# A change to a kernel

A Trainium2 kernel in raw Bass. Each change is traced through the code before it is run; then its result is given, and at the end why.

## The inputs

From the reference program:

~~~python
kernel_name = 'mk_flamingo_gated_d1_seqx_r4_2a80f2'
~~~

The reference program's inputs, by name, type and shape:

~~~text
x: float32 [4, 512, 512]
itok_BxS_13_99985: int32 [4, 512]
ctx_2048: float32 [4, 512, 512]
g_xattn: float32 [1]
g_ffn: float32 [1]
L0_ffn_gate_w: float32 [2048, 512]
L0_ffn_gate_b: float32 [2048]
L0_ffn_val_w: float32 [2048, 512]
L0_ffn_val_b: float32 [2048]
L0_ffn_out_w: float32 [512, 2048]
L0_ffn_out_b: float32 [512]
~~~

## The kernel

This version passes the check below. Parts that the changes do not touch are left out, as marked.

~~~python
import concourse.bass as bass
from concourse import mybir
from contextlib import ExitStack
def gated_block(nc, x, token_ids, ctx_w, g_xattn, g_ffn, gate_w, gate_b, val_w, val_b, out_w, out_b, out):
    f32, f16, bf16 = mybir.dt.float32, mybir.dt.float16, mybir.dt.bfloat16
    i32, u32 = mybir.dt.int32, mybir.dt.uint32
    ALU, ACT, AX = mybir.AluOpType, mybir.ActivationFunctionType, mybir.AxisListType
    P = 128
    B, S, D = x.shape
    N = B * S
    E = ctx_w.shape[0]
    KD = D // P
    H = gate_w.shape[1] // KD
    TILES = N // P
    UNITS = TILES + E - 1
    COLS = N // P
    PER_EXPERT = 25000 // E
    HC = H // D
    G = H // P
    EPS = 1e-5
    MAGIC = 12582912.0
    H_SCALE, W_SCALE, GU_SCALE = 64.0, 256.0, 4.0
    QMAX = 127.0
    CEIL = MAGIC * P
    OFF = 2 * N
    XG, XT, XS = 6, 8, 3
    MEAN, RSTD, TOKEN, ROW = D, D + 1, D + 2, D + 3
    XR = 11
    EARLY = 8
    BOTH = range(EARLY, EARLY + E - 1)
    GAMMA_SLOT = (5, 10, 14)
    PAIRS = 3 * G // 2
    SUMMED = (0, 0, 2, 5, 8, 11, 13, 14, 15, 16, 18, 20, 21, 21, 21, 21, 21, 21, 21)
    ROUNDED = (0, 0, 0, 0, 0, 0, 2, 4, 6, 8, 8, 9, 10, 12, 14, 16, 20, 24, 24, 24, 24)
    SIGNED = (0, 0, 0, 0, 0, 0, 0, 2, 4, 6, 8, 8, 9, 10, 12, 14, 16, 17, 18)
    DVE_SUM = 11
    ACT_SUMS = SUMMED[-1]
    EARLY_SLOT = 15
    WARM = 20
    HOT_POOL = 8
    COPIED = (1, 2, 4, 3, 5, 6)
    PIECES = E * KD // 2
    LOW_DVE = (E - 1) * KD // 2
    x_rows = x.rearrange("b s d -> (b s) d")
    out_rows = out.rearrange("b s d -> (b s) d")
    tok_v = token_ids.rearrange("b (q c) -> (b q) c", c=COLS)
    x1_low = nc.dram_tensor("x1_low", (EARLY * P, ROW), f32, kind="Internal").ap()
    x1_high = nc.dram_tensor("x1_high", (N - EARLY * P, ROW), f32, kind="Internal").ap()
    ctx = ExitStack()
    with ctx:
        def sb(name, shape, dt):
            return ctx.enter_context(nc.sbuf_tensor(name, shape, dt))
        def sem(name):
            return ctx.enter_context(nc.semaphore(name))
# ... lines 55 to 58 left out
        w_hi, w_lo = (w_both[:, i * E * KD * D // 2:(i + 1) * E * KD * D // 2].bitcast(f16).rearrange("p (n d) -> p n d", d=D)
                      for i in range(2))
# ... lines 61 to 65 left out
        guT_hi, guT_lo = turned[:, 2, :], turned[:, 3, :]
# ... lines 67 to 117 left out
        def areas_of(region):
            at = 0
            def area(n, dt=f32):
                nonlocal at
                v = region[:, at:at + n]
                at += n
                assert at <= region.shape[1]
                return v if dt == f32 else v.bitcast(dt)
            return area
        area = areas_of(raw_flat[:, 0:2 * G * D])
        xq = area(D)
        xi = area(D // 2, bf16)
        xiT = area(D, bf16).rearrange("p (b k m) -> p b k m", b=2, m=P)
        sc = area(16 * TILES).rearrange("p (t k) -> p t k", k=16)
        x1_in = area(XR * ROW).rearrange("p (b d) -> p b d", b=XR)
        x_frees = 6
        bias_g, bias_v, bias_o = area(H), area(H), area(D)
        g_sb = area(2 * 2 * D).rearrange("p (b d) -> p b d", b=2)
        v_sb = area(2 * 2 * D).rearrange("p (b d) -> p b d", b=2)
        y_out = xg[:, 4:6, :]
        area = areas_of(w_both[:, :])
        z = area(2 * H).rearrange("p (b d) -> p b d", b=2)
        zq = area(H)
        zi = area(H // 2, bf16)
        ziT = xg[:, 0:4, :].rearrange("p a b -> p (a b)").bitcast(bf16).rearrange("p (b h m) -> p b h m", b=2, m=P)
        banks = ctx.enter_context(nc.psum_tensor("banks", [P, 8, D], f32))
        bank = [banks[:, i, :] for i in range(8)]
        hT_ps, a_ps, guT_ps, y_ps = bank[0:4]
        small = bank[6]
        prefix_ps = small[:, 0:(COLS + 1) * E]
        perm_ps = small[:, 128:128 + UNITS]
        gam_ps = bank[7]
        def a_of(j):
            return bank[7] if isinstance(j, int) and j == 1 else a_ps
        def hT_of(j):
            return hTs[isinstance(j, int) and j == 1]
        w_pair = [banks[:, 4:6, :], banks[:, 2:4, :], banks[:, 6:8, :], banks[:, 4:6, :],
# ... lines 155 to 157 left out
        def o_of(t):
            return {TILES - 3: bank[5], TILES - 2: bank[2], TILES - 1: bank[3]}.get(t, o_ps)
# ... lines 160 to 163 left out
        mask_made, prefix_done, hot_made, perm_done = sem("mask_made"), sem("prefix_done"), sem("hot_made"), sem("perm_done")
        places_read, rows_named, hot_pool = sem("places_read"), sem("rows_named"), sem("hot_pool")
# ... lines 166 to 177 left out
        h_made, hT_done, hThi_made, hTlo_made = sem("h_made"), sem("hT_done"), sem("hThi_made"), sem("hTlo_made")
        a_done, silu_made, gu_made = sem("a_done"), sem("silu_made"), sem("gu_made")
        guT_done, guThi_made, guTlo_made = sem("guT_done"), sem("guThi_made"), sem("guTlo_made")
        y_done, x1_made = sem("y_done"), sem("x1_made")
# ... lines 182 to 184 left out
        x1_loaded = [sem(f"x1_loaded{n}") for n in range(XT)]
        xn_made, x_step, xs_made, xq_made, xi_made, x_turned = (
            sem("xn_made"), sem("x_step"), sem("xs_made"), sem("xq_made"), sem("xi_made"), sem("x_turned"))
        g_done, v_done, g_made, v_made, s_made, z_made, z_last = (
            sem("g_done"), sem("v_done"), sem("g_made"), sem("v_made"), sem("s_made"), sem("z_made"), sem("z_last"))
        zmax_made, z_step, zs_made, zq_made, zi_made, z_turned, z_read = (
            sem("zmax_made"), sem("z_step"), sem("zs_made"), *([sem(f"{name}{half}") for half in range(2)] for name in (
                "zq_made", "zi_made", "z_turned", "z_read")))
        xs2_made, zs2_made, outgam_made, bias_scaled = sem("xs2_made"), sem("zs2_made"), sem("outgam_made"), sem("bias_scaled")
        shift_step, shifts = sem("shift_step"), sem("shifts")
        o_done, o_made, biased, stored = sem("o_done"), sem("o_made"), sem("biased"), [sem("stored0"), sem("stored1")]
        block = ctx.enter_context(nc.Block())
        def flat(ap):
            return ap.rearrange("p a b -> p (a b)")
        @block.sync
        def _(sp):
            sp.dma_start(tok[:, :], tok_v).then_inc(tok_loaded, 16)
            for e in range(E):
                sp.dma_start(flat(raw[:, 2 * G + KD * e:2 * G + KD * (e + 1), :]), ctx_w[e, :, :]).then_inc(ctx_loaded[e], 16)
# ... lines 204 to 217 left out
            def stored_units(count):
                for n in range(XS):
                    sp.wait_ge(scattered[n], 16 * ((count + XS - 1 - n) // XS))
            def load_rows(t):
                if t >= XR:
                    sp.wait_ge(stored[(t - XR) % 2], 16 * ((t - XR) // 2 + 1))
                rows = x1_low[t * P:(t + 1) * P, :] if t < EARLY else x1_high[(t - EARLY) * P:(t - EARLY + 1) * P, :]
                sp.dma_start(x1_in[:, t % XR, :], rows).then_inc(x1_loaded[t % XT], 16)
            def turn_x(t):
                sp.wait_ge(xi_made, t + 1)
                if t >= 2:
                    sp.wait_ge(v_done, 2 * (t - 1))
                sp.dma_start_transpose(xiT[:, t % 2, :, :], xi).then_inc(x_turned, 16)
            def turn_z(t, half):
                sp.wait_ge(zi_made[half], t + 1)
                if t == 0:
                    sp.wait_ge(x1_made, UNITS)
                if t >= 2:
                    sp.wait_ge(z_read[half], t - 1)
                sp.dma_start_transpose(ziT[:, t % 2, half * G // 2:(half + 1) * G // 2, :],
                                       zi[:, half * H // 2:(half + 1) * H // 2]).then_inc(z_turned[half], 16)
            sp.wait_ge(signed, x_frees)
            stored_units(EARLY)
            sp.wait_ge(low_scattered, 16 * len(BOTH))
            for t in range(EARLY):
                load_rows(t)
            sp.wait_ge(signed, G)
            sp.dma_start(bias_g, gate_b.partition_broadcast(P)).then_inc(bias_loaded, 16)
            sp.dma_start(bias_v, val_b.partition_broadcast(P)).then_inc(bias_loaded, 16)
            sp.dma_start(bias_o, out_b.partition_broadcast(P)).then_inc(bias_loaded, 16)
            turn_x(0)
            turn_x(1)
            stored_units(UNITS)
            for t in range(EARLY, XR):
                load_rows(t)
            for t in range(TILES):
                if t >= 1:
                    turn_z(t - 1, 0)
                    turn_z(t - 1, 1)
                if t + 2 < TILES:
                    turn_x(t + 2)
                if t >= 4 and t + 7 < TILES:
                    load_rows(t + 7)
            turn_z(TILES - 1, 1)
            turn_z(TILES - 1, 0)
            for n in range(2):
                sp.wait_ge(stored[n], 16 * TILES // 2)
        @block.gpsimd
        def _(pool):
            nc.gpsimd.memset(one[:, :], 1.0).then_inc(consts32, 1)
            nc.gpsimd.memset(mask[:, COLS, :], 0.0).then_inc(consts16, 1)
            nc.gpsimd.memset(ones16[:, :], 1.0).then_inc(consts16, 1)
            nc.gpsimd.memset(before16[:, :], 1.0).then_inc(consts_made, 1)
# ... lines 271 to 277 left out
            for ap, pattern, first, step in ((iota_unit, [[P, UNITS]], 0, 0), (iota_id, [[1, COLS]], 1, COLS),
                                             (iota_place, [[P, UNITS]], 0, 1), (iota_col, [[1, P]], 0, 0)):
                nc.gpsimd.iota(ap, pattern=pattern, base=first, channel_multiplier=step,
                               allow_small_or_imprecise_dtypes=True).then_inc(consts32, 1)
            for ap, value in ((halves[:, 0, :], -0.5), (halves[:, 1, :], EPS),
                              (magic[:, 0:1], MAGIC), (magic[:, 1:2], -MAGIC), (ones32[:, :], 1.0)):
# ... lines 284 to 286 left out
            def gather(j):
                if j >= XG:
                    pool.wait_ge(x1_made, j - XG + 1)
                nc.gpsimd.indirect_dma_start(
                    out=xg[:, j % XG, :], out_offset=None, in_=x_rows,
                    in_offset=bass.IndirectOffsetOnAxis(ap=gather_at[:, j:j + 1], axis=0)).then_inc(gathered[j % XG], 16)
            def scatter_to(j, rows, high, scattered_to):
                nc.gpsimd.indirect_dma_start(
                    out=rows, out_offset=bass.IndirectOffsetOnAxis(ap=scatter_at[:, high, j:j + 1], axis=0),
                    in_=x1_sb[:, j % XS, :], in_offset=None, bounds_check=rows.shape[0] - 1, oob_is_err=False,
                ).then_inc(scattered_to, 16)
# ... lines 298 to 311 left out
            def rstd_of(var, to, eps, minus_half, eps_const, made):
                nc.gpsimd.tensor_tensor(eps, var, eps_const, ALU.add).then_inc(eps_added, 1)
                eps_adds[0] += 1
                pool.wait_ge(eps_added, eps_adds[0])
                nc.gpsimd.tensor_tensor(to, eps, minus_half, ALU.pow).then_inc(made, 1)
            def unit_rstd(j):
                pool.wait_ge(unit_aggr, j + 1)
                if j >= 2:
                    pool.wait_ge(h_made, j - 1)
                n = j % 2
                rstd_of(mean_var[:, n, 1:2], rstd[:, n:n + 1], var_eps[:, 0, n:n + 1], halves[:, 0, 0:1], halves[:, 1, 0:1], rstd_made)
            rstds = [0]
            def tile_rstd(t):
                pool.wait_ge(x1_loaded[t % XT], 16 * (t // XT + 1))
                of = x1_in[:, t % XR, RSTD:RSTD + 1]
                rstd_of(of, of, var_eps[:, 1, 0:1], halves[:, 0, 0:1], halves[:, 1, 0:1], tile_rstds)
                rstds[0] += 1
                pool.wait_ge(tile_rstds, rstds[0])
                mean = x1_in[:, t % XR, MEAN:MEAN + 1]
                nc.gpsimd.tensor_scalar(mean, mean, of, -1.0, ALU.mult, ALU.mult).then_inc(shifts, 1)
            def first_rstds(count):
                for t in range(count):
                    pool.wait_ge(x1_loaded[t % XT], 16 * (t // XT + 1))
                of, mean = x1_in[:, 0:count, RSTD], x1_in[:, 0:count, MEAN]
                rstd_of(of, of, var_eps[:, 1, 0:count], halves[:, 0, 0:count], halves[:, 1, 0:count], tile_rstds)
                rstds[0] += 1
                pool.wait_ge(tile_rstds, rstds[0])
                nc.gpsimd.tensor_tensor(mean, mean, of, ALU.mult).then_inc(shift_step, 1)
                pool.wait_ge(shift_step, 1)
                nc.gpsimd.tensor_scalar(mean, mean, one[:, 0:1], -1.0, ALU.mult, ALU.mult).then_inc(shifts, count)
            def w_low(p):
                pool.wait_ge(w_scaled, p - LOW_DVE + 1)
                nc.gpsimd.tensor_tensor(flat(w_lo[:, 2 * p:2 * p + 2, :]), flat(raw[:, 2 * G + 2 * p:2 * G + 2 * p + 2, :]),
                                        flat(w_hi[:, 2 * p:2 * p + 2, :]), ALU.subtract).then_inc(wlo_pool, 1)
            def name(j):
                if j >= XS:
                    pool.wait_ge(scattered[j % XS], 16 * (j // XS))
                if j - XS in BOTH:
                    pool.wait_ge(low_scattered, 16 * (j - XS - EARLY + 1))
                nc.gpsimd.tensor_copy(x1_sb[:, j % XS, TOKEN:ROW].bitcast(u32), gather_at[:, j:j + 1]).then_inc(named, 1)
            def round_pair(p):
                m = p // (G // 2)
                if p % (G // 2) == 0:
                    pool.wait_ge(gam_made, m + 1)
                    for q in range(4):
                        pool.wait_ge(raw_loaded[4 * m + q], 16)
                w = flat(raw[:, 2 * p:2 * p + 2, :])
                nc.gpsimd.tensor_scalar(w, w, inv_gam[:, m:m + 1], magic[:, 0:1], ALU.mult, ALU.add).then_inc(rounded, 1)
            def z_pair(t, c, width=2 * D):
                pool.wait_ge(s_made, 2 * t + c + 1)
                pool.wait_ge(v_made, 2 * t + c + 1)
                nc.gpsimd.tensor_tensor(z[:, t % 2, 2 * D * c:2 * D * c + width], g_sb[:, c, 0:width],
                                        v_sb[:, c, 0:width], ALU.mult).then_inc(z_made, 1)
            pool.wait_ge(consts32, 10)
            pool.wait_ge(rows_named, 1)
            for c in range(HOT_POOL):
                nc.gpsimd.tensor_scalar(row_hot[:, c, :], iota_col, row_f[:, c:c + 1], None, ALU.is_equal).then_inc(hot_pool, 1)
            pool.wait_ge(gather_ready, 1)
            for j in range(3):
                gather(j)
            unit_rstd(0)
            gather(3)
            unit_rstd(1)
            unit_rstd(2)
            for j in range(UNITS + 2):
# ... lines 377 to 380 left out
                if j == UNITS + 1:
                    pool.wait_ge(y_done, UNITS)
                    z_pair(0, 0)
                if j + 4 < UNITS:
# ... lines 385 to 400 left out
            def unshift_z(t):
                pool.wait_ge(zq_made[1], t + 1)
                if t >= 1:
                    pool.wait_ge(z_turned[1], 16 * t)
                nc.gpsimd.tensor_scalar(zi[:, H // 2:H], zq[:, H // 2:H], magic[:, 1:2], one[:, 0:1],
                                        ALU.add, ALU.mult).then_inc(zi_made[1], 1)
            def add_bias(t):
                pool.wait_ge(xn_made, t + 1)
                v = x1_in[:, t % XR, 0:D]
                nc.gpsimd.tensor_tensor(v, v, bias_o, ALU.add).then_inc(biased, 1)
            def store(t):
                pool.wait_ge(o_made, t + 1)
                row_at = x1_in[:, t % XR, TOKEN:ROW].bitcast(u32)
                nc.gpsimd.indirect_dma_start(
                    out=out_rows, out_offset=bass.IndirectOffsetOnAxis(ap=row_at, axis=0),
                    in_=y_out[:, t % 2, :], in_offset=None).then_inc(stored[t % 2], 16)
            for t in range(TILES):
                if t >= 2:
# ... lines 419 to 436 left out
        def _(pe):
            pe.wait_ge(consts16, 3)
            pe.wait_ge(mask_made, 1)
            mask_flat = flat(mask[:, :, :])
            nc.tensor.matmul(prefix_ps, before16[:, :], mask_flat, start=True, stop=False)
            for s in range(1, COLS + 1):
                last = nc.tensor.matmul(prefix_ps[:, s * E:], ones16[:, :], mask_flat[:, 0:(COLS + 1 - s) * E],
                                        start=False, stop=(s == COLS))
            last.then_inc(prefix_done, 1)
            pe.wait_ge(unit_hot_made, 1)
            for c in range(COLS):
                if c < HOT_POOL:
                    pe.wait_ge(hot_pool, c + 1)
                else:
                    pe.wait_ge(hot_made, c - HOT_POOL + 1)
                last = nc.tensor.matmul(perm_ps, row_hot[:, c, :], unit_hot[:, 1, c, :],
                                        start=(c == 0), stop=(c == COLS - 1))
            last.then_inc(perm_done, 1)
            pe.wait_ge(whi_made, 1)
            for i in range(WARM):
                nc.tensor.matmul(a_ps, w_hi[:, 0, 0:P], w_hi[:, 1, :], start=True, stop=True)
            def turn_h(j):
                pe.wait_ge(h_made, j + 1)
                for k in range(KD):
                    last = nc.tensor.transpose(hT_ps[:, k * P:(k + 1) * P], h_sb[:, k * P:(k + 1) * P], ident32[:, :])
                last.then_inc(hT_done, 1)
            def expert_of(j):
                return pe.value_load(expert_row[0:1, bass.ds(j, 1)], min_val=0, max_val=(E - 1) * KD)
            def product(acc, hi, lo, e4, experts=None, between=None):
                if experts is not None:
                    pe.wait_ge(whi_made, experts * KD // 2)
                for i, (a, w) in enumerate(((hi, w_hi), (lo, w_hi), (hi, w_lo))):
                    if i == 2 and experts is not None:
                        pe.wait_ge(wlo_made, min(experts * KD // 2, LOW_DVE))
                        if experts == E:
                            pe.wait_ge(wlo_pool, PIECES - LOW_DVE)
                    if i == 1 and between is not None:
                        between()
                    for k in range(KD):
                        last = nc.tensor.matmul(acc[:, :], a[:, k * P:(k + 1) * P], flat(w[:, bass.ds(e4 + k, 1), :]),
                                                start=(k == 0 and i == 0), stop=(k == KD - 1 and i == 2))
                return last
            def turn_gu(j):
                pe.wait_ge(gu_made, j + 1)
                for k in range(KD):
                    last = nc.tensor.transpose(guT_ps[:, k * P:(k + 1) * P], gu_sb[:, k * P:(k + 1) * P], ident32[:, :])
                last.then_inc(guT_done, 1)
            def sum_gamma(m):
                pe.wait_ge(abs_summed, min(G // 2 * (m + 1), ACT_SUMS))
                if m == 2:
                    pe.wait_ge(abs_summed_dve, PAIRS - ACT_SUMS)
                pe.wait_ge(consts32, 10)
                if m:
                    pe.wait_ge(gam_made, m)
                of = slice(G // 2 * m, G // 2 * (m + 1))
                nc.tensor.matmul(gam_ps[:, of], ones32[:, :], abs_sum[:, of], start=True, stop=True).then_inc(gam_done, 1)
            def slot(j, before=True, unit=True, after=True, gamma=None, between=None):
                first = isinstance(j, int) and j == 1
                if first:
                    pe.wait_ge(wlo_made, 3)
                if before and not first:
                    turn_gu(j - 1)
                if unit:
                    e4 = expert_of(j)
                    pe.wait_ge(hTlo_made, j + 1)
                    product(a_of(j), *hT_of(j), e4, j + 1 if isinstance(j, int) and j < E else None, between).then_inc(a_done, 1)
                if gamma is not None:
                    sum_gamma(gamma)
                if first:
                    turn_gu(j - 1)
                if after:
                    turn_h(j + 1)
                if before:
                    e4 = expert_of(j - 1)
                    pe.wait_ge(guTlo_made, j)
                    if not (isinstance(j, int) and j == 1):
                        pe.wait_ge(x1_made, j - 1)
                    product(y_ps, guT_hi, guT_lo, e4).then_inc(y_done, 1)
            turn_h(0)
            pe.wait_ge(experts_ready, 1)
            def turn_second():
                pe.wait_ge(hTlo_made, 1)
                turn_h(1)
            slot(0, before=False, after=False, between=turn_second)
            for j in range(1, GAMMA_SLOT[2] + 1):
                slot(j, gamma=GAMMA_SLOT.index(j) if j in GAMMA_SLOT else None)
            with pe.Fori(GAMMA_SLOT[2] + 1, UNITS - 1) as j:
                slot(j)
            slot(UNITS - 1, after=False)
            def gate(t, n, c, pair, start=False):
                if not start:
                    pe.wait_ge(v_made, n - 1)
                for b in range(2):
                    for k in range(KD):
                        last = nc.tensor.matmul(ring[pair][:, b, :], flat(xiT[:, bass.ds(t % 2, 1), k, :]),
                                                tern[:, k * HC + 2 * c + b, :], start=(k == 0), stop=(k == KD - 1))
                last.then_inc(g_done, 1)
            def val(t, n, c, pair, start=False):
                if not start:
                    pe.wait_ge(g_made, n)
                for b in range(2):
                    for k in range(KD):
                        last = nc.tensor.matmul(ring[pair][:, b, :], flat(xiT[:, bass.ds(t % 2, 1), k, :]),
                                                tern[:, G + k * HC + 2 * c + b, :], start=(k == 0), stop=(k == KD - 1))
                last.then_inc(v_done, 1)
            def down(t, half, start=False, to=o_ps, order=(0, 1)):
                pe.wait_ge(z_turned[half], 16 * (t + 1))
                if half == order[0] and to is o_ps:
                    if start:
                        pe.wait_ge(signed, PAIRS)
                    else:
                        pe.wait_ge(o_made, t)
                for k in range(half * G // 2, (half + 1) * G // 2):
                    last = nc.tensor.matmul(to, flat(ziT[:, bass.ds(t % 2, 1), k, :]), tern[:, 2 * G + k, :],
                                            start=(k == order[0] * G // 2), stop=(k == (order[1] + 1) * G // 2 - 1))
                last.then_inc(z_read[half], 1)
            def ffn_slot(t, third, downs=True, start_down=False):
                pe.wait_ge(x_turned, 16 * (t + 1))
                gate(t, 2 * t, 0, third)
                val(t, 2 * t, 0, (third + 1) % 3)
                if downs:
                    down(t - 3, 0, start_down)
                gate(t, 2 * t + 1, 1, (third + 2) % 3)
                val(t, 2 * t + 1, 1, third)
                if downs:
                    down(t - 3, 1)
            turn_gu(UNITS - 1)
            pe.wait_ge(x_turned, 16)
            pe.wait_ge(signed, G)
            gate(0, 0, 0, 0, start=True)
            val(0, 0, 0, 1, start=True)
            e4 = expert_of(UNITS - 1)
            pe.wait_ge(guTlo_made, UNITS)
            pe.wait_ge(x1_made, UNITS - 1)
            product(y_ps, guT_hi, guT_lo, e4).then_inc(y_done, 1)
            pe.wait_ge(g_made, 1)
            gate(0, 1, 1, 0, start=True)
            pe.wait_ge(v_made, 1)
            val(0, 1, 1, 1, start=True)
            pe.wait_ge(x1_made, UNITS)
            ffn_slot(1, 2, downs=False)
            ffn_slot(2, 0, downs=False)
            ffn_slot(3, 1, start_down=True)
            with pe.Fori(0, 3) as r:
# ... lines 581 to 596 left out
        def _(act):
            act.wait_ge(consts32, 1)
            nc.scalar.activation(tanh_g[:, 0:1], one[:, :], ACT.Silu).then_inc(silu_first, 1)
            def w_high(p):
                if p % 2 == 0:
                    act.wait_ge(ctx_loaded[p // 2], 16)
                nc.scalar.activation(flat(w_hi[:, 2 * p:2 * p + 2, :]), flat(raw[:, 2 * G + 2 * p:2 * G + 2 * p + 2, :]),
                                     ACT.Copy, scale=W_SCALE).then_inc(whi_made, 1)
            def w_copy(p):
                if p == 2:
                    act.wait_ge(places_read, 1)
                elif p == 5:
                    act.wait_ge(gu_made, 2)
                elif p == 3 or p == 4:
                    act.wait_ge(wlo_made, 1 if p == 3 else 4)
                nc.scalar.activation(flat(w_pair[p]), flat(raw[:, 2 * G + 2 * p:2 * G + 2 * p + 2, :]),
                                     ACT.Copy, scale=W_SCALE).then_inc(w_copied, 1)
            def w_scale(p):
                act.wait_ge(whi_made, p + 1)
                w = flat(raw[:, 2 * G + 2 * p:2 * G + 2 * p + 2, :])
                nc.scalar.activation(w, w, ACT.Copy, scale=W_SCALE).then_inc(w_scaled, 1)
# ... lines 618 to 629 left out
            def h_hi(j):
                act.wait_ge(hT_done, j + 1)
                nc.scalar.activation(hT_of(j)[0], hT_ps[:, :], ACT.Copy, scale=H_SCALE).then_inc(hThi_made, 1)
            def silu(j):
                act.wait_ge(a_done, j + 1)
                nc.scalar.activation(gu_sb[:, :], a_of(j)[:, :], ACT.Silu, scale=1 / (H_SCALE * W_SCALE)).then_inc(silu_made, 1)
            def gu_hi(j):
                act.wait_ge(guT_done, j + 1)
                nc.scalar.activation(guT_hi, guT_ps[:, :], ACT.Copy, scale=GU_SCALE).then_inc(guThi_made, 1)
            def sum_abs(p):
                act.wait_ge(raw_loaded[p // 2], 16)
                if p:
                    act.wait_ge(abs_summed, p)
                if p == G:
                    act.wait_ge(high_ready, 1)
                nc.scalar.activation(flat(tern[:, 2 * p:2 * p + 2, :]), flat(raw[:, 2 * p:2 * p + 2, :]), ACT.Abs,
                                     accum_out=abs_sum[:, p:p + 1]).then_inc(abs_summed, 1)
            def sign_pair(p):
                act.wait_ge(rounded, p + 1)
                nc.scalar.activation(flat(tern[:, bass.ds(2 * p, 2), :]), flat(raw[:, bass.ds(2 * p, 2), :]), ACT.Sign,
                                     bias=magic[:, 1:2]).then_inc(signed, 1)
# ... lines 651 to 655 left out
            def slot(j):
# ... lines 657 to 682 left out
                for p in signs[first_sign:]:
                    sign_pair(p)
            def x_round(t):
                act.wait_ge(xs_made, t + 1)
                if not (isinstance(t, int) and t == 0):
                    act.wait_ge(xi_made, t)
                nc.scalar.activation(xq, xn, ACT.Identity, scale=flat(sc[:, bass.ds(t, 1), 2:3]),
                                     bias=magic[:, 0:1]).then_inc(xq_made, 1)
            def x_unshift(t):
                act.wait_ge(xq_made, t + 1)
                if not (isinstance(t, int) and t == 0):
                    act.wait_ge(x_turned, 16 * t)
                nc.scalar.activation(xi, xq, ACT.Identity, bias=magic[:, 1:2]).then_inc(xi_made, 1)
            def z_round(t, half, start=False):
                act.wait_ge(zs_made, t + 1)
                if not start:
                    act.wait_ge(zi_made[half], t)
                a, b = half * H // 2, (half + 1) * H // 2
                nc.scalar.activation(zq[:, a:b], flat(z[:, bass.ds(t % 2, 1), a:b]), ACT.Identity,
                                     scale=flat(sc[:, bass.ds(t, 1), 12:13]), bias=magic[:, 0:1]).then_inc(zq_made[half], 1)
            def norm(t):
                act.wait_ge(shifts, t + 1)
                if not (isinstance(t, int) and t == 0):
                    act.wait_ge(xq_made, t)
                of = flat(x1_in[:, bass.ds(t % XR, 1), :])
                nc.scalar.activation(xn, of[:, 0:D], ACT.Identity, scale=of[:, RSTD:RSTD + 1],
                                     bias=of[:, MEAN:MEAN + 1]).then_inc(xn_made, 1)
            def unshift_z(t, start=False):
                act.wait_ge(zq_made[0], t + 1)
                if not start:
                    act.wait_ge(z_turned[0], 16 * t)
                nc.scalar.activation(zi[:, 0:H // 2], zq[:, 0:H // 2], ACT.Identity, bias=magic[:, 1:2]).then_inc(zi_made[0], 1)
            def silu_gate(t, c):
                act.wait_ge(g_made, 2 * t + c + 1)
                nc.scalar.activation(g_sb[:, c, :], g_sb[:, c, :], ACT.Silu).then_inc(s_made, 1)
            def ffn_slot(t, before=True, start=False, after=True, ahead=True, last=False):
                silu_gate(t, 0)
                if start:
                    for p in range(PAIRS - 3, PAIRS):
                        sign_pair(p)
                if before:
                    z_round(t - 1, 0, start)
                    if last:
                        silu_gate(t, 1)
                    unshift_z(t - 1, start)
                    z_round(t - 1, 1, start)
                if not last:
                    silu_gate(t, 1)
                if after:
                    x_round(t + 2)
                    x_unshift(t + 2)
                if ahead:
                    norm(t + 3)
            for j in range(UNITS):
                slot(j)
            gu_hi(UNITS - 1)
            silu_gate(0, 0)
            x_round(2)
            x_unshift(2)
            norm(3)
            silu_gate(0, 1)
            for p in range(SIGNED[-1], PAIRS - 3):
                sign_pair(p)
            act.wait_ge(y_done, UNITS)
            ffn_slot(1, start=True)
            with act.Fori(2, TILES - 3) as t:
                ffn_slot(t)
            ffn_slot(TILES - 3, ahead=False)
            ffn_slot(TILES - 2, after=False, ahead=False)
            ffn_slot(TILES - 1, after=False, ahead=False, last=True)
            z_round(TILES - 1, 0)
        @block.vector
        def _(dve):
            steps = [0]
            def then(ins):
                steps[0] += 1
                ins.then_inc(route_step, 1)
                dve.wait_ge(route_step, steps[0])
# ... lines 761 to 767 left out
            for k in range(1, E - 1):
                v.tensor_tensor(mask[:, 0:COLS, k], ge[:, k - 1, :], ge[:, k, :], ALU.subtract)
            v.tensor_copy(mask[:, 0:COLS, E - 1], ge[:, E - 2, :]).then_inc(mask_made, 1)
            v.memset(base[:, 0:1], 0.0)
            dve.wait_ge(prefix_done, 1)
# ... lines 773 to 780 left out
            then(v.tensor_scalar(unit_a, slot_f, -(P - 1) / 2, CEIL, ALU.add, ALU.add))
            then(v.tensor_scalar(unit_f, unit_a, -CEIL, None, ALU.add))
            v.tensor_tensor(row_f, slot_f, unit_f, ALU.subtract).then_inc(rows_named, 1)
            dve.wait_ge(consts32, 10)
            then(v.tensor_tensor(unit_hot[:, 0, :, :], iota_unit.unsqueeze(1).broadcast_to([P, COLS, UNITS]),
                                 unit_f.unsqueeze(2).broadcast_to([P, COLS, UNITS]), ALU.is_equal))
            v.tensor_tensor(unit_hot[:, 1, :, :], unit_hot[:, 0, :, :],
                            iota_id.unsqueeze(2).broadcast_to([P, COLS, UNITS]), ALU.mult).then_inc(unit_hot_made, 1)
            dve.wait_ge(rows_named, 1)
            for c in range(HOT_POOL, COLS):
                v.tensor_scalar(row_hot[:, c, :], iota_col, row_f[:, c:c + 1], None, ALU.is_equal).then_inc(hot_made, 1)
            dve.wait_ge(perm_done, 1)
            v.tensor_scalar(gather_at[:, :], perm_ps, -1.0, 0.0, ALU.add, ALU.max).then_inc(gather_ready, 1)
            then(v.tensor_scalar(exp_f[:, 0, :], iota_unit, base[:, 1:2], None, ALU.is_ge))
            for k in range(2, E):
                then(v.scalar_tensor_tensor(exp_f[:, k - 1, :], iota_unit, base[:, k:k + 1],
                                            exp_f[:, k - 2, :], ALU.is_ge, ALU.add))
            v.tensor_scalar(expert_row[:, :], exp_f[0:1, E - 2, :], float(KD), None, ALU.mult).then_inc(experts_ready, 1)
            def w_low(p):
                dve.wait_ge(whi_made, p + 1)
                dve.wait_ge(w_copied, COPIED[p])
                v.scalar_tensor_tensor(flat(w_lo[:, 2 * p:2 * p + 2, :]), flat(w_pair[p]), 1.0,
                                       flat(w_hi[:, 2 * p:2 * p + 2, :]), ALU.mult, ALU.subtract).then_inc(wlo_made, 1)
            def unit_rows(j):
                return flat(xg[:, bass.ds(j % XG, 1), :])
            def norm(j):
                dve.wait_ge(rstd_made, j + 1)
                n = j % 2
                v.tensor_scalar(h_sb[:, :], unit_rows(j), mean_var[:, n, 0:1], rstd[:, n:n + 1],
                                ALU.subtract, ALU.mult).then_inc(h_made, 1)
            def unit_stats(j):
                dve.wait_ge(gathered[j % XG], j // XG * 16 + 16)
                if j:
                    dve.wait_ge(unit_aggr, j)
                v.bn_stats(bn6[:, 0, :], unit_rows(j)).then_inc(unit_bn, 1)
                dve.wait_ge(unit_bn, j + 1)
                if j >= 2:
                    dve.wait_ge(h_made, j - 1)
                v.bn_aggr(mean_var[:, j % 2, :], bn6[:, 0, :]).then_inc(unit_aggr, 1)
            def h_low(j):
                dve.wait_ge(hThi_made, j + 1)
                v.scalar_tensor_tensor(hT_of(j)[1], hT_ps[:, :], H_SCALE, hT_of(j)[0], ALU.mult, ALU.subtract).then_inc(hTlo_made, 1)
            def gu(j):
                dve.wait_ge(silu_made, j + 1)
                v.scalar_tensor_tensor(gu_sb[:, :], a_of(j)[:, :], 1 / (H_SCALE * W_SCALE), gu_sb[:, :],
                                       ALU.mult, ALU.mult).then_inc(gu_made, 1)
            def gu_low(j):
                dve.wait_ge(guThi_made, j + 1)
                v.scalar_tensor_tensor(guT_lo, guT_ps[:, :], GU_SCALE, guT_hi, ALU.mult, ALU.subtract).then_inc(guTlo_made, 1)
            def x1(j):
                dve.wait_ge(y_done, j + 1)
                if j >= XS:
                    dve.wait_ge(scattered[j % XS], 16 * (j // XS))
                if j - XS in BOTH:
                    dve.wait_ge(low_scattered, 16 * (j - XS - EARLY + 1))
                v.scalar_tensor_tensor(x1_sb[:, j % XS, 0:D], y_ps[:, :], y_scale[:, 0:1], xg[:, j % XG, :],
                                       ALU.mult, ALU.add).then_inc(x1_made, 1)
            def x1_bn_stats(j):
                dve.wait_ge(x1_made, j + 1)
                v.bn_stats(bn6[:, 1, :], x1_sb[:, j % XS, 0:D]).then_inc(x1_bn, 1)
            def x1_aggr(j):
                dve.wait_ge(x1_bn, j + 1)
                v.bn_aggr(x1_sb[:, j % XS, MEAN:MEAN + 2], bn6[:, 1, :]).then_inc(x1_stats, 1)
            def gamma(m):
                dve.wait_ge(gam_done, m + 1)
                v.tensor_reduce(gam_sum[:, m:m + 1], gam_ps[:, G // 2 * m:G // 2 * (m + 1)], AX.X, ALU.add).then_inc(gam_step, 1)
                dve.wait_ge(gam_step, 2 * m + 1)
                v.tensor_scalar(gam[:, m:m + 1], gam_sum[:, m:m + 1], 1 / (H * D), 1e-5, ALU.mult, ALU.max).then_inc(gam_step, 1)
                dve.wait_ge(gam_step, 2 * m + 2)
                v.reciprocal(inv_gam[:, m:m + 1], gam[:, m:m + 1]).then_inc(gam_made, 1)
            def padding_before():
                then(v.tensor_tensor(padding, ceiled, prefix_ps[:, COLS * E:(COLS + 1) * E], ALU.subtract))
                for k in range(1, E):
                    v.tensor_scalar(shift[:, k - 1, :], iota_unit, base[:, k:k + 1], padding[:, k - 1:k], ALU.is_ge, ALU.mult)
                then(v.tensor_scalar(absent, perm_ps, 0.5, float(OFF), ALU.is_lt, ALU.mult))
                v.tensor_tensor(place_of, iota_place, absent, ALU.add).then_inc(places_read, 1)
            def scatter_places():
                dve.wait_ge(places_read, 1)
                for k in range(1, E - 1):
                    then(v.tensor_tensor(place_of, place_of, shift[:, k - 1, :], ALU.subtract))
                then(v.tensor_tensor(place_of, place_of, shift[:, E - 2, :], ALU.subtract))
                v.tensor_scalar(scatter_at[:, 0, :], place_of, 0.0, None, ALU.add).then_inc(scatter_ready, 1)
            def high_places():
                then(v.tensor_scalar(absent, place_of, float(EARLY * P), float(OFF), ALU.is_lt, ALU.mult))
                v.scalar_tensor_tensor(scatter_at[:, 1, :], place_of, -float(EARLY * P), absent,
                                       ALU.add, ALU.add).then_inc(high_ready, 1)
            def sum_abs(p):
                dve.wait_ge(raw_loaded[p // 2], 16)
                v.tensor_reduce(abs_sum[:, p:p + 1], flat(raw[:, 2 * p:2 * p + 2, :]), AX.X, ALU.add,
                                apply_absolute_value=True).then_inc(abs_summed_dve, 1)
            w_low(0)
            w_low(1)
# ... lines 873 to 883 left out
            dve.wait_ge(tanh_made, 1)
            v.tensor_scalar(y_scale[:, :], tanh_g[:, 0:1], 1 / (GU_SCALE * W_SCALE), None, ALU.mult).then_inc(yscale_made, 1)
            dve.wait_ge(yscale_made, 1)
            def col(t, k):
                return sc[:, t, k:k + 1]
            def x_max(t):
                dve.wait_ge(xn_made, t + 1)
                v.tensor_reduce(col(t, 0), xn, AX.X, ALU.max, apply_absolute_value=True).then_inc(x_step, 1)
            def x_gamma(t):
                dve.wait_ge(x_step, 2 * t + 1)
                v.tensor_scalar(col(t, 1), col(t, 0), 1e-5, 1 / QMAX, ALU.max, ALU.mult).then_inc(x_step, 1)
            def x_scales(t):
                dve.wait_ge(x_step, 2 * t + 2)
                v.reciprocal(col(t, 2), col(t, 1)).then_inc(xs_made, 1)
                v.tensor_scalar(col(t, 3), gam[:, 0:1], col(t, 1), None, ALU.mult).then_inc(xs2_made, 1)
                v.tensor_scalar(col(t, 4), gam[:, 1:2], col(t, 1), None, ALU.mult).then_inc(xs2_made, 1)
            def pre_gate(t, c):
                n = 2 * t + c
                if c == 0:
                    dve.wait_ge(xs2_made, 2 * (t + 1))
                dve.wait_ge(g_done, n + 1)
                if n >= 2:
                    dve.wait_ge(z_made, n - 1)
                v.scalar_tensor_tensor(g_sb[:, c, :], flat(ring[(4 * t + 2 * c + 1) % 3 if t else 0]), col(t, 3), bias_g[:, 2 * c * D:2 * (c + 1) * D],
                                       ALU.mult, ALU.add).then_inc(g_made, 1)
            def pre_val(t, c):
                n = 2 * t + c
                dve.wait_ge(v_done, n + 1)
                if n >= 2:
                    dve.wait_ge(z_made, n - 1)
                v.scalar_tensor_tensor(v_sb[:, c, :], flat(ring[(4 * t + 2 * c + 2) % 3 if t else 1]), col(t, 4), bias_v[:, 2 * c * D:2 * (c + 1) * D],
                                       ALU.mult, ALU.add).then_inc(v_made, 1)
            def z_max(t, c):
                dve.wait_ge(z_made, 2 * t + c + 1)
                v.tensor_reduce(col(t, 5 + c), z[:, t % 2, 2 * D * c:2 * D * (c + 1)], AX.X, ALU.max,
                                apply_absolute_value=True).then_inc(zmax_made, 1)
            def z_max_both(t):
                dve.wait_ge(zmax_made, 2 * t + 2)
                v.tensor_scalar(col(t, 9), col(t, 5), col(t, 6), 1e-5, ALU.max, ALU.max).then_inc(z_step, 1)
            def z_gamma(t):
                dve.wait_ge(z_step, 2 * t + 1)
                v.tensor_scalar(col(t, 11), col(t, 9), 1 / QMAX, None, ALU.mult).then_inc(z_step, 1)
            def z_scales(t):
                dve.wait_ge(z_step, 2 * t + 2)
                v.reciprocal(col(t, 12), col(t, 11)).then_inc(zs_made, 1)
                v.tensor_scalar(col(t, 13), col(t, 11), out_gam[:, 0:1], None, ALU.mult).then_inc(zs2_made, 1)
            def finish(t):
                dve.wait_ge(z_read[0 if t == TILES - 1 else 1], t + 1)
                dve.wait_ge(biased, t + 1)
                dve.wait_ge(zs2_made, t + 1)
                if t == 0:
                    dve.wait_ge(x1_made, UNITS)
                if t >= 2:
                    dve.wait_ge(stored[t % 2], 16 * (t // 2))
                v.scalar_tensor_tensor(y_out[:, t % 2, :], o_of(t), col(t, 13), x1_in[:, t % XR, 0:D],
                                       ALU.mult, ALU.add).then_inc(o_made, 1)
            for j in range(UNITS):
# ... lines 941 to 968 left out
                if j == UNITS - 1:
                    dve.wait_ge(bias_loaded, 48)
                    v.tensor_tensor(out_gam[:, :], gam[:, 2:3], tanh_g[:, 1:2], ALU.mult).then_inc(outgam_made, 1)
                    v.tensor_scalar(bias_o, bias_o, tanh_g[:, 1:2], None, ALU.mult).then_inc(bias_scaled, 1)
                if j >= 1:
                    x1(j - 1)
# ... lines 975 to 1014 left out
            dve.wait_ge(v_made, 2 * TILES)
            v.tensor_tensor(z[:, t % 2, H - D:H], g_sb[:, 1, last], v_sb[:, 1, last], ALU.mult).then_inc(z_last, 1)
            z_max(t, 0)
            dve.wait_ge(z_last, 1)
            z_max(t, 1)
            z_max_both(t)
            z_gamma(t)
            z_scales(t)
            half = slice(H // 2, H)
            dve.wait_ge(zs_made, TILES)
            dve.wait_ge(zi_made[1], t)
            v.tensor_scalar(zq[:, half], z[:, t % 2, half], col(t, 12), MAGIC, ALU.mult, ALU.add).then_inc(zq_made[1], 1)
            for half in (1, 0):
                dve.wait_ge(zq_made[half], TILES)
                dve.wait_ge(z_turned[half], 16 * t)
                v.tensor_scalar(zi[:, half * H // 2:(half + 1) * H // 2], zq[:, half * H // 2:(half + 1) * H // 2],
                                -MAGIC, None, ALU.add).then_inc(zi_made[half], 1)
            for t in range(TILES - 4, TILES):
                finish(t)
_INS = ["x", "itok_BxS_13_99985", "ctx_2048", "g_xattn", "g_ffn", "L0_ffn_gate_w", "L0_ffn_gate_b",
        "L0_ffn_val_w", "L0_ffn_val_b", "L0_ffn_out_w", "L0_ffn_out_b"]
def kernel(**inputs):
    import numpy as np
    import concourse.bacc as bacc
    from concourse.bass_utils import run_bass_kernel_spmd as run
    nc = bacc.Bacc("TRN2", target_bir_lowering=False, num_devices=1)
    arrays, args = {}, []
    for name in _INS:
# ... lines 1043 to 1050 left out
        args.append(nc.dram_tensor(f"in_{name}", a.shape, mybir.dt.from_np(a.dtype), kind="ExternalInput").ap())
    out = nc.dram_tensor("out_0", inputs["x"].shape, mybir.dt.float32, kind="ExternalOutput").ap()
# ... lines 1053 to 1055 left out
~~~

## The check

Each version is built for the chip and then run in the instruction-level simulator with its race detector on. The run must end, and the outputs must be finite and agree with the reference within bounds. A version can fail by a data race, a semaphore race, a deadlock, NaN or inf, wrong values, a read of memory that it has not written, or a refusal by the build. The simulator fills memory that was never written with NaN and refuses most reads of bytes that still belong to an earlier tile. The race detector takes semaphore waits and drains, with what follows from them, as order. Queue order serves between TensorE's matmuls and transposes, except in the row-tile case below; on another engine it does not order a compute instruction's write after an earlier compute instruction's read, whatever the distance. It also counts as data races, when nothing orders them, two engines on one PSUM bank and 32-partition quadrant, reads included; two matmuls from different row tiles of one tiling mode into one bank and quadrant; and two Pool instructions in which different Q7 cores both read or both write the same 16 partitions, the cores being counted from each operand's start partition. A wait on an engine's compute instruction covers its earlier compute instructions. Most reads of SBUF or PSUM bytes last written under another tensor's name are refused, padding included.

## Change 1, to the kernel above

~~~diff
--- before.py
+++ after.py
@@ -37,7 +37,7 @@
     ACT_SUMS = SUMMED[-1]
     EARLY_SLOT = 15
     WARM = 20
-    HOT_POOL = 8
+    HOT_DVE = 13
     COPIED = (1, 2, 4, 3, 5, 6)
     PIECES = E * KD // 2
     LOW_DVE = (E - 1) * KD // 2
@@ -129,12 +129,13 @@
         xi = area(D // 2, bf16)
         xiT = area(D, bf16).rearrange("p (b k m) -> p b k m", b=2, m=P)
         sc = area(16 * TILES).rearrange("p (t k) -> p t k", k=16)
-        x1_in = area(XR * ROW).rearrange("p (b d) -> p b d", b=XR)
+        x1_in = area(-(-XR * ROW // 8) * 8)[:, 0:XR * ROW].rearrange("p (b d) -> p b d", b=XR)
         x_frees = 6
         bias_g, bias_v, bias_o = area(H), area(H), area(D)
         g_sb = area(2 * 2 * D).rearrange("p (b d) -> p b d", b=2)
         v_sb = area(2 * 2 * D).rearrange("p (b d) -> p b d", b=2)
         y_out = xg[:, 4:6, :]
+        zi_last = g_sb[:, 0, :].bitcast(bf16)
         area = areas_of(w_both[:, :])
         z = area(2 * H).rearrange("p (b d) -> p b d", b=2)
         zq = area(H)
@@ -234,8 +235,9 @@
                     sp.wait_ge(x1_made, UNITS)
                 if t >= 2:
                     sp.wait_ge(z_read[half], t - 1)
+                of = zi_last if t == TILES - 1 else zi
                 sp.dma_start_transpose(ziT[:, t % 2, half * G // 2:(half + 1) * G // 2, :],
-                                       zi[:, half * H // 2:(half + 1) * H // 2]).then_inc(z_turned[half], 16)
+                                       of[:, half * H // 2:(half + 1) * H // 2]).then_inc(z_turned[half], 16)
             sp.wait_ge(signed, x_frees)
             stored_units(EARLY)
             sp.wait_ge(low_scattered, 16 * len(BOTH))
@@ -247,6 +249,7 @@
             sp.dma_start(bias_o, out_b.partition_broadcast(P)).then_inc(bias_loaded, 16)
             turn_x(0)
             turn_x(1)
+            turn_x(2)
             stored_units(UNITS)
             for t in range(EARLY, XR):
                 load_rows(t)
@@ -254,7 +257,7 @@
                 if t >= 1:
                     turn_z(t - 1, 0)
                     turn_z(t - 1, 1)
-                if t + 2 < TILES:
+                if 1 <= t < TILES - 2:
                     turn_x(t + 2)
                 if t >= 4 and t + 7 < TILES:
                     load_rows(t + 7)
@@ -364,7 +367,7 @@
                                         v_sb[:, c, 0:width], ALU.mult).then_inc(z_made, 1)
             pool.wait_ge(consts32, 10)
             pool.wait_ge(rows_named, 1)
-            for c in range(HOT_POOL):
+            for c in range(HOT_DVE, COLS):
                 nc.gpsimd.tensor_scalar(row_hot[:, c, :], iota_col, row_f[:, c:c + 1], None, ALU.is_equal).then_inc(hot_pool, 1)
             pool.wait_ge(gather_ready, 1)
             for j in range(3):
@@ -445,10 +448,10 @@
             last.then_inc(prefix_done, 1)
             pe.wait_ge(unit_hot_made, 1)
             for c in range(COLS):
-                if c < HOT_POOL:
-                    pe.wait_ge(hot_pool, c + 1)
+                if c < HOT_DVE:
+                    pe.wait_ge(hot_made, c + 1)
                 else:
-                    pe.wait_ge(hot_made, c - HOT_POOL + 1)
+                    pe.wait_ge(hot_pool, c - HOT_DVE + 1)
                 last = nc.tensor.matmul(perm_ps, row_hot[:, c, :], unit_hot[:, 1, c, :],
                                         start=(c == 0), stop=(c == COLS - 1))
             last.then_inc(perm_done, 1)
@@ -462,16 +465,18 @@
                 last.then_inc(hT_done, 1)
             def expert_of(j):
                 return pe.value_load(expert_row[0:1, bass.ds(j, 1)], min_val=0, max_val=(E - 1) * KD)
-            def product(acc, hi, lo, e4, experts=None, between=None):
+            def product(acc, hi, lo, e4, low_made, experts=None, between=None):
                 if experts is not None:
                     pe.wait_ge(whi_made, experts * KD // 2)
-                for i, (a, w) in enumerate(((hi, w_hi), (lo, w_hi), (hi, w_lo))):
-                    if i == 2 and experts is not None:
+                for i, (a, w) in enumerate(((hi, w_hi), (hi, w_lo), (lo, w_hi))):
+                    if i == 1 and between is not None:
+                        between()
+                    if i == 1 and experts is not None:
                         pe.wait_ge(wlo_made, min(experts * KD // 2, LOW_DVE))
                         if experts == E:
                             pe.wait_ge(wlo_pool, PIECES - LOW_DVE)
-                    if i == 1 and between is not None:
-                        between()
+                    if i == 2:
+                        pe.wait_ge(*low_made)
                     for k in range(KD):
                         last = nc.tensor.matmul(acc[:, :], a[:, k * P:(k + 1) * P], flat(w[:, bass.ds(e4 + k, 1), :]),
                                                 start=(k == 0 and i == 0), stop=(k == KD - 1 and i == 2))
@@ -498,8 +503,9 @@
                     turn_gu(j - 1)
                 if unit:
                     e4 = expert_of(j)
-                    pe.wait_ge(hTlo_made, j + 1)
-                    product(a_of(j), *hT_of(j), e4, j + 1 if isinstance(j, int) and j < E else None, between).then_inc(a_done, 1)
+                    pe.wait_ge(hThi_made, j + 1)
+                    product(a_of(j), *hT_of(j), e4, (hTlo_made, j + 1),
+                            j + 1 if isinstance(j, int) and j < E else None, between).then_inc(a_done, 1)
                 if gamma is not None:
                     sum_gamma(gamma)
                 if first:
@@ -508,10 +514,10 @@
                     turn_h(j + 1)
                 if before:
                     e4 = expert_of(j - 1)
-                    pe.wait_ge(guTlo_made, j)
+                    pe.wait_ge(guThi_made, j)
                     if not (isinstance(j, int) and j == 1):
                         pe.wait_ge(x1_made, j - 1)
-                    product(y_ps, guT_hi, guT_lo, e4).then_inc(y_done, 1)
+                    product(y_ps, guT_hi, guT_lo, e4, (guTlo_made, j)).then_inc(y_done, 1)
             turn_h(0)
             pe.wait_ge(experts_ready, 1)
             def turn_second():
@@ -566,9 +572,9 @@
             gate(0, 0, 0, 0, start=True)
             val(0, 0, 0, 1, start=True)
             e4 = expert_of(UNITS - 1)
-            pe.wait_ge(guTlo_made, UNITS)
+            pe.wait_ge(guThi_made, UNITS)
             pe.wait_ge(x1_made, UNITS - 1)
-            product(y_ps, guT_hi, guT_lo, e4).then_inc(y_done, 1)
+            product(y_ps, guT_hi, guT_lo, e4, (guTlo_made, UNITS)).then_inc(y_done, 1)
             pe.wait_ge(g_made, 1)
             gate(0, 1, 1, 0, start=True)
             pe.wait_ge(v_made, 1)
@@ -718,6 +724,9 @@
             def ffn_slot(t, before=True, start=False, after=True, ahead=True, last=False):
                 silu_gate(t, 0)
                 if start:
+                    x_round(t + 2)
+                    x_unshift(t + 2)
+                    norm(t + 3)
                     for p in range(PAIRS - 3, PAIRS):
                         sign_pair(p)
                 if before:
@@ -744,7 +753,7 @@
             for p in range(SIGNED[-1], PAIRS - 3):
                 sign_pair(p)
             act.wait_ge(y_done, UNITS)
-            ffn_slot(1, start=True)
+            ffn_slot(1, start=True, after=False, ahead=False)
             with act.Fori(2, TILES - 3) as t:
                 ffn_slot(t)
             ffn_slot(TILES - 3, ahead=False)
@@ -787,7 +796,7 @@
             v.tensor_tensor(unit_hot[:, 1, :, :], unit_hot[:, 0, :, :],
                             iota_id.unsqueeze(2).broadcast_to([P, COLS, UNITS]), ALU.mult).then_inc(unit_hot_made, 1)
             dve.wait_ge(rows_named, 1)
-            for c in range(HOT_POOL, COLS):
+            for c in range(HOT_DVE):
                 v.tensor_scalar(row_hot[:, c, :], iota_col, row_f[:, c:c + 1], None, ALU.is_equal).then_inc(hot_made, 1)
             dve.wait_ge(perm_done, 1)
             v.tensor_scalar(gather_at[:, :], perm_ps, -1.0, 0.0, ALU.add, ALU.max).then_inc(gather_ready, 1)
@@ -1024,10 +1033,10 @@
             dve.wait_ge(zs_made, TILES)
             dve.wait_ge(zi_made[1], t)
             v.tensor_scalar(zq[:, half], z[:, t % 2, half], col(t, 12), MAGIC, ALU.mult, ALU.add).then_inc(zq_made[1], 1)
+            dve.wait_ge(z_made, 2 * TILES - 1)
             for half in (1, 0):
                 dve.wait_ge(zq_made[half], TILES)
-                dve.wait_ge(z_turned[half], 16 * t)
-                v.tensor_scalar(zi[:, half * H // 2:(half + 1) * H // 2], zq[:, half * H // 2:(half + 1) * H // 2],
+                v.tensor_scalar(zi_last[:, half * H // 2:(half + 1) * H // 2], zq[:, half * H // 2:(half + 1) * H // 2],
                                 -MAGIC, None, ALU.add).then_inc(zi_made[half], 1)
             for t in range(TILES - 4, TILES):
                 finish(t)
~~~

### Trace

**Step 1. The hunks.**
- `HOT_POOL = 8` becomes `HOT_DVE = 13`: the `row_hot` split and `hot_made`/`hot_pool` counts.
- `x1_in` area is padded; `zi_last = g_sb[:, 0, :].bitcast(bf16)` is new.
- `turn_z` reads `zi_last` for the last tile.
- `turn_x(2)` moves ahead of `stored_units(UNITS)`; the loop issues tiles 3 upward.
- Pool, PE and DVE hot loops follow the new split.
- `product` runs (hi,hi), (hi,lo weights), (lo,hi weights); its callers wait on `hThi_made`/`guThi_made` first and pass the low wait in.
- ACT `ffn_slot(1)` does `x_round(3)`, `x_unshift(3)`, `norm(4)` early.
- The DVE tail writes `zi_last`, drops `z_turned[half], 16 * t`, and adds `z_made, 2 * TILES - 1`.

**Step 2. Sizes.** `PAIRS` is consistent with 24, so G=16, H=2048, D=512; table lengths 19 and 21 give UNITS=19, TILES=16, E=4. ROW=515, so `x1_in` is 5665 floats, padded to 5672. The area sum is 512+256+512+256+5672+4608+2048+2048 = 15912, within 16384. `g_sb` starts at float 11816, byte 47264 = 32·1477 from the region's start, so the padding restores a 32-byte multiple for the transpose source. `g_sb[:, 0, :]` holds 1024 floats, or 2048 bf16, exactly H. `bias_*`, `g_sb` and `v_sb` move by seven floats, ending within raw row 31, still covered by `signed, G`.

**Step 3. Hot split.** DVE increments `hot_made` 13 times for c=0..12, and PE waits `c + 1`. Pool handles c=13..15, and PE waits `c - 13 + 1`, namely 1, 2, 3. Pool still waits `rows_named, 1`. Every c has one writer and one matching wait.

**Step 4. Product order.** Could a low operand be read early? At i=0 the matmuls read `hi` after `hThi_made, j + 1`; at i=2 `pe.wait_ge(*low_made)` precedes `lo`. The `w_lo` reads at i=1 follow `wlo_made, min(...)` and, for experts 4, `wlo_pool, 2`. In slot 0, `turn_second` waits `hTlo_made, 1` before writing bank 0, and unit 1 goes to the other `hTs` pair. In later slots `turn_h(j+1)` follows the i=2 wait, so DVE has left `hT_ps`. Likewise `turn_gu` for the next unit follows `guTlo_made`.

DVE may now read bank 0 or 2 while PE writes `a_ps` (bank 1), bank 7 for unit 1, or `y_ps` (bank 3): the banks differ. `slot(1)` retains `wlo_made, 3` before bank 7, and `x1_made, j - 1` still protects `y_ps`. The first and last accumulation flags remain on the same i and k positions, so the sum keeps its three terms.

**Step 5. The early `turn_x(2)`.** Can it hang? It needs `xi_made` 3 and `v_done` 2. ACT makes xi 2 with `x_round(2)`, `x_unshift(2)` after `silu_gate(0, 0)`; PE reaches `val(0, 1, 1, 1)` after the last `y_ps` product. Among printed lines neither needs row loads 8 to 10, which SP issues afterwards. The loop with `1 <= t < TILES - 2` then issues 3 through 15, each once. `x_unshift(2)` waits `x_turned, 32`, so successive x transposes do not share `x_turned` while in flight.

**Step 6. The early ACT block.** `x_round(3)` needs `xs_made` 4, `x_unshift(3)` needs `x_turned` 48, and `norm(4)` needs `shifts` 5 and `xq_made` 4. The moved `turn_x(2)` supplies 48. The outer `norm(3)` has already run; the loop at t=2 continues with `x_round(4)` and `norm(5)`, with no repeat or omission. The DVE tile loop and the Pool calls that raise `shifts` are left out, so their order cannot be checked; nothing printed forms a cycle.

**Step 7. Bytes of `zi_last`.** `z_made` 31 is Pool's `z_pair(15, 0)`, the last reader of `g_sb[:, 0, :]`, itself after `silu_gate(15, 0)` through `s_made`. DVE waits for it, so the overwrite is ordered. The `z_last` instruction reads `g_sb[:, 1, last]`, disjoint. Both halves are written before `turn_z(15)` reads, through `zi_made[half], 16`.

**Step 8. Do mixed increments on `zi_made` race?** For half 1, DVE waits `zi_made[1], 15` before making zq. For half 0, `zq_made[0], 16` comes from ACT `z_round(15, 0)`, which itself waits `zi_made[0], 15`. The DVE increment is therefore always the sixteenth.

**Step 9. What did the removed wait do?** Formerly DVE waited `z_turned[half], 240` before writing zi, then incremented `zi_made[half]` to 16; SP waited for 16 before `turn_z(15, half)`. So transpose 15 was issued only after transpose 14 of that half had delivered its full count. That wait also ordered the semaphore, in addition to protecting zi.

Is the order restored elsewhere? For `turn_z(15, 1)` SP now waits `zi_made[1], 16` and `z_read[1], 14`. `z_read` 14 means `down(13, 1)` ended, hence `z_turned[1]` reached 224. DVE's wait on `zi_made[1], 15` covers Pool's `unshift_z(14)`, which waits `z_turned[1], 16 * 14` = 224. Through `zq_made[0], 16`, ACT's `unshift_z(14)` likewise waits 224 on half 0. DVE's other tail waits include `zs_made`, `z_made` and `v_made`; silu, gate and val of tile 15 need rings and `x_turned`, none needs `down(14)`. No printed line requires 240 before transpose 15 is issued.

**Step 10. Consequence.** SP issues `turn_z(14, 0)`, `turn_z(14, 1)`, then `turn_z(15, 1)`, `turn_z(15, 0)`. Both tiles of one half increment the same `z_turned[half]`. PE's `down` waits `z_turned[half], 16 * (t + 1)`, which is 240 for tile 14. Starting at 224, increments from transpose 15 can help reach 240 while transpose 14 is incomplete. The Trainium skill's DMA page warns of exactly this: a shared semaphore can satisfy the earlier threshold with a later DMA's engine completions, and completion is not FIFO per issuing engine. Sharing the SP queue supplies no order.

**Step 11. Data side.** `ziT` slots are 0 for tile 14 and 1 for tile 15; slot 1's previous reader, `down(13)`, is covered by `z_read[half], 14`. The sources differ too. A stale read of slot 0 by `down(14)` would only follow from the ambiguous wait, making the semaphore the first fault.

**Step 12. Weighing.** The other regions close on their printed waits; the hidden schedules leave some risk in step 6. The decisive fault is the lost 240 ordering on `z_turned`: the wait for tile 14 can be met by tile 15's increments. The forecast is a semaphore race, unless the detector treats the two SP transposes as completing in order.

Verdict before the run: it fails with a semaphore race (chance of passing: 14 in 100).

### Result

The version failed with a semaphore race.

~~~text
SemaphoreRace: PE (I-4831) waits for semaphore $209 z_turned1 >= 240, which can be met by SP (I-252) (incremented it to 240) and also by SP (I-255) (incremented it to 256): on hardware the wait may pass after either.
~~~

## Trying a fix

Steps 9 and 10 found this: SP I-252 is `turn_z(14, 1)`, I-255 is `turn_z(15, 1)`, and PE's 240 is `down(14, 1)`. Half 0 shares the slip. SP must wait for 240 before either last transpose; waiting there keeps DVE's early `zi_last` writes.

~~~diff
--- before.py
+++ after.py
@@ -236,4 +236,6 @@
                 if t >= 2:
                     sp.wait_ge(z_read[half], t - 1)
+                if t == TILES - 1:
+                    sp.wait_ge(z_turned[half], 16 * t)
                 of = zi_last if t == TILES - 1 else zi
                 sp.dma_start_transpose(ziT[:, t % 2, half * G // 2:(half + 1) * G // 2, :],
~~~

Both increments to 256 now follow the full 240 of their half, so neither can stand in for transpose 14. The new waits should not hang: both transposes of tile 14 are issued before them and do not need tile 15's. Counts and space stay as they were. The remaining risk is a fault hidden behind this one, likely in the left-out DVE and Pool loops around the early `norm(4)`. Chance of passing: 86 in 100.

The patched version passed the check.

The run confirms that the added SP wait clears the race and that the early ACT block does not deadlock; the patched version was not run on a chip. The fault is cured for both halves, and DVE's early `zi_last` writes stay. Given up is the overlap of transposes 14 and 15 of one half. "SP must wait for 240" is too strong: separate semaphores for tile 15's transposes would also separate the counts.

## Why change 1 failed

The rule is in the message, and the Trainium skill's DMA page gives the mechanism: engines post their increments separately, so a later DMA's can fill an earlier count. Before the change, DVE's wait on `z_turned[half]`, ahead of its `zi_made` increment, kept the last two transposes of a half apart. Without it PE could read `ziT` slot 0 before the data has landed, so a chip run is exposed too (not run).

The trace in hindsight. The forecast was right, and for the right cause. Step 9 decided it, by asking what the removed wait ordered besides `zi` and finding only 224 guaranteed; step 10 then named the wait that the message reports for half 1. The message settles the closing hedge of step 12: the checker does not take the two SP transposes as completing in order. Step 6's doubt is settled by the patched version, which passed with the early ACT block unchanged. Step 7 took the 31st `z_made` to be `z_pair(15, 0)`, and step 8 the last `zi_made` increments to be DVE's, with Pool's tile loop partly left out; the pass is consistent with both readings.

To carry over. When a wait is removed because its buffer has been replaced, check whether it also kept two DMAs that increment one semaphore from being in flight together; if so, and a wait that counts only the earlier DMA can be met by either, give the later one its own semaphore, or an order after that wait or after the earlier DMA's full count.
